# A change to a kernel

A Trainium2 kernel in raw Bass. Each change is traced through the code before it is run; then its result is given, and at the end why.

## The inputs

From the reference program:

~~~python
kernel_name = 'mk_seq_preln_d1_jaxref_r4_0d9228'
~~~

The reference program's inputs, by name, type and shape:

~~~text
L0_attn_x: float32 [2, 2048, 256]
L0_attn_Wq: float32 [256, 256]
L0_attn_bq: float32 [256]
L0_attn_Wk: float32 [256, 256]
L0_attn_bk: float32 [256]
L0_attn_Wv: float32 [256, 256]
L0_attn_bv: float32 [256]
L0_attn_Wo: float32 [256, 256]
L0_attn_bo: float32 [256]
L0_attn_nrope_freq: float32 [1]
L0_ffn_gate_w: float32 [8, 256]
L0_ffn_w_up: float32 [8, 768, 256]
L0_ffn_w_down: float32 [8, 256, 384]
L0_ffn_sg_gate: float32 [384, 256]
L0_ffn_sg_up: float32 [384, 256]
L0_ffn_sg_down: float32 [256, 384]
~~~

## The kernel

This version passes the check below. Parts that the changes do not touch are left out, as marked.

~~~python
import concourse.bass as bass
from concourse import mybir
from contextlib import ExitStack
import numpy as np
def add_ffn_kernel(nc, x, wq, bq, wk, bk, wv, bv, wo, bo, freq, gate_t, experts, out):
    F32, F16, I32, U32 = mybir.dt.float32, mybir.dt.float16, mybir.dt.int32, mybir.dt.uint32
    ALU, ACT, AX = mybir.AluOpType, mybir.ActivationFunctionType, mybir.AxisListType
    ds = bass.ds
    P = 128
    N, D = x.shape
    B, H, HD = 2, 4, 64
    T = N // B
    NT, TB = N // P, T // P
    KD = D // P
    QB = 512
    NQ = T // QB
    NK = T // P
    HP = H // 2
    NBLK = B * NQ * HP
# ... lines 20 to 26 stand in the diff
    UPW = KD * 2 * FF
    DNW = 3 * D
    EARLY = 6
# ... lines 30 to 36 stand in the diff
    ROT = 2.0 * np.pi / (T - 1)
    ctx = ExitStack()
    with ctx:
        def sb(name, shape, dt):
            return ctx.enter_context(nc.sbuf_tensor(name, shape, dt))
        def sem(name):
            return ctx.enter_context(nc.semaphore(name))
        UP16 = EARLY * UPW * 2
        QK16 = H * T
        wide = sb("wide", [P, UP16 + 4 * QK16 + 2 * TB * D], F16)
# ... lines 47 to 53 stand in the diff
        Q2 = wide[:, UP16 + 3 * QK16:UP16 + 4 * QK16].rearrange("p (h t) -> p h t", h=H)
        V = wide[:, UP16 + 4 * QK16:].bitcast(F32).rearrange("p (t d) -> p t d", t=TB)
        xres = sb("xres", [P, NT, D], F32)
        ring = sb("ring", [P, 4 * 2 * QB], F32)
        Pr = ring[:, :].rearrange("p (s h q) -> p s h q", s=4, h=2)
        accp = sb("accp", [P, 2, QB], F32)
        accd = sb("accd", [P, 2, QB], F32)
        pvraw = sb("pvraw", [P, QB], F32)
        recip = sb("recip", [P, QB], F32)
        OT = sb("OT", [P, HP, QB], F32)
        stage = sb("stage", [P, 2, CH], F32)
        wqkv = sb("wqkv", [P, 2, KD, 3 * D], F16)
        wo_sb = sb("wo_sb", [P, KD, D], F32)
        bias = sb("bias", [P, 3 * D], F32)
        bo_sb = sb("bo_sb", [P, D], F32)
        cos = sb("cos", [P, TB, RH], F32)
        sin = sb("sin", [P, TB, RH], F32)
        mt = sb("mt", [P, 2 * QB // P, P], F16)
        mx = sb("mx", [P, 2 * QB // P, T // 512], F32)
        m8 = sb("m8", [P, 2 * QB // P], F32)
        idf = sb("idf", [P, P], F32)
        idh = sb("idh", [P, P], F16)
        ones = sb("ones", [P, HD], F32)
        stats = sb("stats", [P, NT, 6], F32)
        mean = sb("mean", [P, NT], F32)
        dm = sb("dm", [P, TB], F32)
        var = sb("var", [P, TB], F32)
        rstd = sb("rstd", [P, NT], F32)
# ... lines 82 to 87 stand in the diff
        xn = [slot(0, s, D) for s in range(2)]
        xh = [slot(512, s, D).bitcast(F16).rearrange("p (a d) -> p a d", a=2) for s in range(2)]
        xT = [slot(1024, s, D).bitcast(F16).rearrange("p (a c) -> p a c", a=4) for s in range(2)]
        qk = [slot(1536, s, 2 * D) for s in range(2)]
        ra = slot(2560, 0, 256).rearrange("p (h c j) -> p h c j", h=2 * H, c=2)
# ... lines 93 to 99 stand in the diff
        iot = sb("iot", [P, SLOT_TILES + 16 + 8], F32)
# ... lines 101 to 108 stand in the diff
        def half(i):
            return banks[i].bitcast(F16)
        def spair(s):
            return psum[:, 2 * s:2 * s + 2, :]
        xtp = [half(4 + s)[:, 0:512].rearrange("p (a c) -> p a c", a=4) for s in range(2)]
        q1ps = half(6)[:, 0:512].rearrange("p (h c) -> p h c", h=H)
        qlps = half(6)[0:HD, 512:1024].rearrange("p (h c) -> p h c", h=H)
        kps = half(7)[:, 0:512].rearrange("p (h c) -> p h c", h=H)
        mtps = half(7).rearrange("p (h c) -> p h c", h=2)
        pvps = banks[6]
        def upc(m, part):
            return w_up[:, ds(m * (4 * FF) + part * 2 * FF, 2 * FF)]
        x_in = [sem(f"x_in{b}") for b in range(B)]; f_in = sem("f_in"); w_in = sem("w_in"); b_in = sem("b_in"); k_in = sem("k_in")
        pset = sem("pset"); dset = sem("dset"); aset = sem("aset"); ln_ready = sem("ln_ready")
        dch = sem("dch"); sums_done = sem("sums_done"); mom = sem("mom"); root = sem("root")
        xn_ready = sem("xn_ready"); xhi_ready = sem("xhi_ready"); xlo_ready = sem("xlo_ready")
        xtp_ready = sem("xtp_ready"); xt_ready = sem("xt_ready")
        qkv_ready = sem("qkv_ready"); qk_ready = sem("qk_ready"); v_ready = sem("v_ready")
        ra_ready = sem("ra_ready"); rope_done = sem("rope_done")
        hi_done = sem("hi_done"); qlo_done = sem("qlo_done"); tr_q = sem("tr_q"); tr_k = sem("tr_k")
        q_stored = sem("q_stored"); k_stored = sem("k_stored")
        a_ready = sem("a_ready"); max_done = sem("max_done"); m8_done = sem("m8_done")
        negm = sem("negm"); mT_ready = sem("mT_ready"); mrow = sem("mrow")
        s_ready = sem("s_ready"); exp_done = sem("exp_done"); pv_done = sem("pv_done")
        pacc = sem("pacc"); dacc = sem("dacc"); accp_free = sem("accp_free")
# ... lines 134 to 148 stand in the diff
            return not (isinstance(k, int) and k < 2)
        def schedule(e, b, *stages):
            def tick(k):
                for ahead, stage_ in stages:
                    if 0 <= k + ahead < TB:
                        stage_(b, k + ahead, (k + ahead) % 2)
            for k in range(-NORM, 0):
                tick(k)
            with e.Fori(0, (TB - NORM) // 2) as i:
                for j in range(2):
                    for ahead, stage_ in stages:
                        stage_(b, i * 2 + j + ahead, (j + ahead) % 2)
            for k in range((TB - NORM) // 2 * 2, TB):
                tick(k)
        def row_sums(dve, t):
            nc.vector.bn_stats(stats[:, ds(t, 1), :].rearrange("p a n -> p (a n)"),
                               xres[:, ds(t, 1), :].rearrange("p a d -> p (a d)")).then_inc(sums_done, 1)
        def moments(dve, t, c):
            st, mu, va = stats[:, ds(t, TB), :], mean[:, ds(t, TB)], var[:, :]
# ... lines 168 to 182 left out
        def moments_end(dve, t, c):
# ... lines 184 to 186 left out
            nc.vector.tensor_copy(rstd[:, ds(t, TB)], var[:, :]).then_inc(root, 1)
# ... lines 188 to 192 left out
        def blocks(e, b, prologue, block, last):
            n = b * (NQ * HP)
            prologue(n, b)
            block(n, b, 0, 0, (0, 1), False, None)
            with e.Fori(0, NQ - 1) as q:
                m = b * (2 * NQ - 2) + q * 2
                block(n + q * 2 + 1, b, q, 1, (q + 1, 0), False, m)
                block(n + q * 2 + 2, b, q + 1, 0, (q + 1, 1), True, m + 1)
            block(n + 2 * NQ - 1, b, NQ - 1, 1, None, False, None)
            last(n, b)
        block_ = nc.Block()
        block_.__enter__()
        @block_.sync
        def _(sp):
            for c in range(4):
                sp.dma_start(xres[:, 8 * c:8 * c + 8, :],
                             x[c * 1024:(c + 1) * 1024, :].rearrange("(t p) d -> p t d", p=P)).then_inc(x_in[c // 2], 16)
            for i, w in enumerate((wq, wk, wv)):
# ... lines 211 to 223 stand in the diff
                    sp.wait_ge(wl_done, i * 2 + j + 1)
                    sp.dma_start(stage[:, j, :], experts[:, ds((i * 2 + j + 2) * CH, CH)]).then_inc(st_in[j], 16)
        @block_.gpsimd
        def _(pool):
            pool.memset(idf[:, :], 0.0).then_inc(pset, 1)
            pool.memset(idh[:, :], 0.0).then_inc(pset, 1)
            pool.iota(jpos[:, 0:RH], pattern=[[1, RH]], base=0, channel_multiplier=0,
                      allow_small_or_imprecise_dtypes=True).then_inc(pset, 1)
            pool.iota(jpos[:, RH:RH + TB], pattern=[[P, TB]], base=0, channel_multiplier=1,
                      allow_small_or_imprecise_dtypes=True).then_inc(pset, 1)
            pool.wait_ge(pset, 4)
            for m in (idf, idh):
                pool.affine_select(out=m[:, :], in_=m[:, :], compare_op=ALU.not_equal, fill=1.0,
                                   base=0, pattern=[[-1, P]], channel_multiplier=1).then_inc(pset, 1)
            pool.memset(ones[:, :], 1.0).then_inc(pset, 1)
            pool.memset(mt[:, :, :].rearrange("p a c -> p (a c)").bitcast(U32), 0).then_inc(pset, 1)
            pool.wait_ge(pset, 8)
            pool.memset(K2[HD:P, :, :].rearrange("p a c -> p (a c)").bitcast(U32), 0).then_inc(pset, 1)
            pool.memset(Q2[HD:P, :, :].rearrange("p a c -> p (a c)").bitcast(U32), 0).then_inc(pset, 1)
            pool.wait_ge(pset, 10)
# ... lines 244 to 256 stand in the diff
            for ahead in (rope_done, pacc):
                pool.sem_inc(ahead, AHEAD)
            def none(b, k, s):
                pass
            def rope(b, k, s):
                g = b * TB + k
                X = qk[s].rearrange("p (h c j) -> p h c j", h=2 * H, c=4)[:, :, 2:4, :]
                cb = cos[:, ds(k, 1), :].unsqueeze(2).broadcast_to([P, 2 * H, 2, RH])
                sbb = sin[:, ds(k, 1), :].unsqueeze(2).broadcast_to([P, 2 * H, 2, RH])
                pool.wait_ge(qk_ready, g + 1)
                pool.wait_ge(rope_done, (g) * 2 + AHEAD)
                pool.tensor_tensor(ra, X, cb, ALU.mult).then_inc(ra_ready, 1)
                pool.tensor_tensor(rb, X, sbb, ALU.mult).then_inc(ra_ready, 1)
                pool.wait_ge(ra_ready, (g + 1) * 2)
                pool.tensor_tensor(X[:, :, 0, :], ra[:, :, 0, :], rb[:, :, 1, :], ALU.subtract).then_inc(rope_done, 1)
                pool.tensor_tensor(X[:, :, 1, :], ra[:, :, 1, :], rb[:, :, 0, :], ALU.add).then_inc(rope_done, 1)
            def prologue(n, b):
                pool.wait_ge(xn_ready, b * TB + TB)
                bo4 = bo_sb[:, :].unsqueeze(1).broadcast_to([P, 4, D])
                for c in range(4):
                    xs = xres[:, ds(b * TB + 4 * c, 4), :]
                    pool.tensor_tensor(xs, xs, bo4, ALU.add).then_inc(bo_added, 1)
            def block(n, b, q, hp, nxt, add, m):
                pool.wait_ge(accp_free, n + 1)
                for j in range(1, 13):
                    pool.wait_ge(exp_done, n * NK + j + 1)
                    if j == 1:
                        pool.tensor_tensor(accp[:, :, :], Pr[:, 0, :, :], Pr[:, 1, :, :], ALU.add).then_inc(pacc, 1)
                    else:
                        pool.wait_ge(pacc, n * 12 + j - 1 + AHEAD)
                        pool.tensor_tensor(accp[:, :, :], accp[:, :, :], Pr[:, j % 4, :, :], ALU.add).then_inc(pacc, 1)
# ... lines 288 to 290 left out
            with pool.Fori(0, B) as b:
# ... lines 292 to 294 left out
        def _(act):
            for ahead in (q_stored, pv_copied):
                act.sem_inc(ahead, AHEAD)
            act.dma_start(sm[:, 0:1], freq.rearrange("(a n) -> a n", a=1).broadcast_to([P, 1])).then_inc(f_in, 16)
            for i, v in enumerate((bq, bk, bv)):
                act.dma_start(bias[:, i * D:(i + 1) * D],
                              v.rearrange("(a n) -> a n", a=1).broadcast_to([P, D])).then_inc(b_in, 16)
            act.dma_start(bo_sb[:, :], bo.rearrange("(a n) -> a n", a=1).broadcast_to([P, D])).then_inc(b_in, 16)
# ... lines 303 to 327 left out
            def s3(b, k, s):
# ... lines 329 to 332 left out
                nc.scalar.activation(qtok[s].rearrange("p h (a c) -> p h a c", a=2),
                                     qv.unsqueeze(2).broadcast_to([P, H, 2, HD]), ACT.Copy).then_inc(hi_done, 1)
                nc.scalar.activation(ktok[s][:, :, 0:HD], kv, ACT.Copy).then_inc(hi_done, 1)
            def s3b(b, k, s):
                g = b * TB + k
                act.wait_ge(tr_q, g + 1)
                nc.scalar.activation(Q1[:, :, ds(k * P, P)], q1ps, ACT.Copy).then_inc(q_stored, 1)
                nc.scalar.activation(Q2[0:HD, :, ds(k * P, P)], qlps, ACT.Copy).then_inc(q_stored, 1)
            def none(*a):
                pass
            def block(n, b, q, hp, nxt, add, m):
                for kt in range(NK):
# ... lines 345 to 354 left out
                    if kt == 5 and m is not None:
                        act.wait_ge(st_in[1 - hp], b * ((NQ - 1) * 16) + (q + (hp == 1)) * 16)
                        nc.scalar.activation(upc(m, 0), stage[:, 1 - hp, :], ACT.Copy, scale=XS_).then_inc(wh_done, 1)
# ... lines 358 to 360 left out
            with act.Fori(0, B) as b:
# ... lines 362 to 364 left out
        def _(dve):
# ... lines 366 to 375 left out
            dve.wait_ge(pset, 4)
            link(nc.vector.tensor_scalar(jpos[:, 0:RH], jpos[:, 0:RH], sm[:, 5:6], None, ALU.mult))
            dve.wait_ge(aset, 3)
            link(nc.vector.tensor_tensor(ang, jpos[:, RH:RH + TB].unsqueeze(2).broadcast_to([P, TB, RH]),
                                         jpos[:, 0:RH].unsqueeze(1).broadcast_to([P, TB, RH]), ALU.mult))
# ... lines 381 to 399 left out
            nc.vector.sem_inc(dacc, 3)
            for ahead in (ot_ready, recip_done, k_stored, wo_added):
                dve.sem_inc(ahead, AHEAD)
            def s1(b, k, s):
# ... lines 404 to 406 left out
                nc.vector.tensor_scalar(xn[s], xres[:, ds(g, 1), :].rearrange("p a d -> p (a d)"),
                                        mean[:, ds(g, 1)], rstd[:, ds(g, 1)], ALU.subtract, ALU.mult).then_inc(xn_ready, 1)
# ... lines 409 to 412 left out
            def s2(b, k, s):
# ... lines 414 to 419 left out
                nc.vector.scalar_tensor_tensor(out=V[:, ds(k, 1), :].rearrange("p a d -> p (a d)"),
# ... lines 421 to 429 left out
            def s3b(b, k, s):
                g = b * TB + k
                dve.wait_ge(tr_k, g + 1)
                nc.vector.tensor_copy(K1[:, :, ds(k * P, P)], kps).then_inc(k_stored, 1)
                nc.vector.tensor_copy(K2[0:HD, :, ds(k * P, P)], kps[0:HD]).then_inc(k_stored, 1)
# ... lines 435 to 437 left out
            def max_col(n):
# ... lines 439 to 441 left out
                nc.vector.tensor_scalar(mt[:, :, HD:HD + 1], m8[:, :].unsqueeze(2), -1.0, None, ALU.mult).then_inc(negm, 1)
            def max_row(n, b, q, hp):
                dve.wait_ge(mT_ready, n + 1)
                nc.vector.tensor_copy(Q2[HD:HD + 1, 2 * hp:2 * hp + 2, ds(q * QB, QB)], mtps[HD:HD + 1]).then_inc(mrow, 1)
# ... lines 446 to 452 left out
            def add_out(b, q, r):
                dve.wait_ge(wo_ready, (b * NQ + q) * 2 + r + 1)
                xs = xres[:, ds(b * TB + q * 4 + 2 * r, 2), :]
                nc.vector.tensor_tensor(xs, banks[7][:, :].rearrange("p (a d) -> p a d", a=2), xs, ALU.add).then_inc(wo_added, 1)
# ... lines 457 to 461 left out
            def block(n, b, q, hp, nxt, add, m):
                for kt in range(NK):
# ... lines 464 to 484 left out
                    if kt == 12 and m is not None:
                        dve.wait_ge(wh_done, m + 1)
                        nc.vector.scalar_tensor_tensor(out=upc(m, 1), in0=stage[:, 1 - hp, :], scalar=XS_, in1=upc(m, 0),
                                                       op0=ALU.mult, op1=ALU.subtract).then_inc(wl_done, 1)
                    if kt == 14:
# ... lines 490 to 493 left out
                        nc.vector.tensor_tensor(accd[:, :, :], accd[:, :, :], accp[:, :, :], ALU.add).then_inc(dacc, 1)
                        dve.wait_ge(dacc, n * 3 + 5)
                        nc.vector.sem_inc(accp_free, 1)
                dve.wait_ge(exp_done, n * NK + 16)
                nc.vector.tensor_tensor(accd[:, :, :], accd[:, :, :], Pr[:, 3, :, :], ALU.add).then_inc(dacc, 1)
            def last(n, b):
                for j in range(4):
                    reciprocals(n + 8, j)
                normed(n + 8, 1)
                moments(dve, b * -TB + TB, b + 1)
                add_out(b, NQ - 1, 0)
                moments_end(dve, b * -TB + TB, b + 1)
                add_out(b, NQ - 1, 1)
            with dve.Fori(0, B) as b:
                schedule(dve, b, (NORM, s1), (SPLIT, s1b), (PROJ, s2), (STORE, s3b), (SPLITQK, s3))
                blocks(dve, b, prologue, block, last)
# ... lines 510 to 516 stand in the diff
                g = b * TB + k
                pe.wait_ge(xlo_ready, g + 1)
                if reused(k):
                    pe.wait_ge(xt_ready, g - 1)
                for a in range(4):
                    m = nc.tensor.transpose(xtp[s][:, a, :], xh[s][:, a // 2, (a % 2) * P:(a % 2 + 1) * P], idh[:, :])
                m.then_inc(xtp_ready, 1)
            def s2(b, k, s):
                g = b * TB + k
                pe.wait_ge(xt_ready, g + 1)
                if reused(k):
                    pe.wait_ge(v_ready, g - 1)
                parts = [(xp, wp, c) for xp, wp in ((0, 0), (0, 1), (1, 0)) for c in range(KD)]
                for o, (bank, lo, hi) in enumerate(((2 * s, 0, 2 * D), (2 * s + 1, 2 * D, 3 * D))):
                    for j, (xp, wp, c) in enumerate(parts):
                        m = nc.tensor.matmul(banks[bank][:, 0:hi - lo], xT[s][:, 2 * xp + c, :], wqkv[:, wp, c, lo:hi],
# ... lines 533 to 547 left out
            def a_mm(n, q, hp, a):
# ... lines 549 to 552 left out
                nc.tensor.matmul(banks[4 + a % 2][:, :], Q1[:, h, ds(q * QB + qt * P, P)], K1[:, h, kc * 512:(kc + 1) * 512],
# ... lines 554 to 559 left out
            def scores(n, q, hp, kt, between=None):
                for hh in range(2):
# ... lines 562 to 565 left out
                    nc.tensor.matmul(o, K1[:, h, kt * P:(kt + 1) * P], Q1[:, h, ds(q * QB, QB)], start=True, stop=False)
                    m = nc.tensor.matmul(o, K2[:, h, kt * P:(kt + 1) * P], Q2[:, h, ds(q * QB, QB)], start=False, stop=True)
# ... lines 568 to 636 left out
            with pe.Fori(0, B) as b:
# ... lines 638 to 640 left out
        xn2 = [accp[:, s // 2, s % 2 * D:(s % 2 + 1) * D] for s in range(4)]
        xf = [accd[:, s // 2, s % 2 * D:(s % 2 + 1) * D].rearrange("p (k c) -> p k c", k=KD) for s in range(4)]
        st_w = [stage[:, 0, :], stage[:, 1, :], ring[:, 0:CH], ring[:, CH:2 * CH]]
        spare = [stage[:, :, :].rearrange("p a n -> p (a n)"), OT[:, :, :].rearrange("p a n -> p (a n)"),
                 wqkv[:, :, :, :].rearrange("p a k n -> p (a k n)").bitcast(F32)]
        def col(i, n=NT * 8, o=0):
# ... lines 647 to 650 left out
        i8 = col(1).bitcast(U32).rearrange("p (t e) -> p t e", e=8)
        i8f = col(2, NT * 2).rearrange("p (t k) -> p t k", k=2)
        oh = [col(3 + k).rearrange("p (t e) -> p t e", e=8) for k in range(2)]
        m16 = col(5, 128).bitcast(F16)
# ... lines 655 to 662 left out
        posf = col(13, NT * 2).rearrange("p (k t) -> p k t", k=2)
        tcmp = col(14, SLOT_TILES * 7).rearrange("p (j e) -> p j e", e=7)
# ... lines 665 to 667 left out
        exf = col(13, SLOT_TILES, 160)
# ... lines 669 to 671 left out
        def dnc(e, part):
            return w_dn[:, ds(e * (2 * DNW), 2 * DNW)].rearrange("p (k a d) -> p k a d", k=3, a=2)[:, :, part, :]
        def source(d):
            return NE * UPW + d * DNW
        def flow(e, stages, early=None, weights=None, middle=None, rest=None):
            def tick(k, j):
                for ahead, stage_ in stages:
                    if not isinstance(k, int) or 0 <= k + ahead < NT:
# ... lines 680 to 684 left out
            with e.Fori(0, TB // 4 - 1) as i:
# ... lines 686 to 693 left out
            with e.Fori(0, TB // 4) as i:
                for j in range(4):
                    tick(i * 4 + (TB - 4 + j), j)
            for k in range(NT - 4, NT):
# ... lines 698 to 705 left out
        def _(sp):
            def piece(i, j):
                o = i * (2 * CH) + (2 * EARLY + j) * CH if j < 2 else i * (2 * DNW) + source(j - 2)
                sp.dma_start(st_w[j], experts[:, ds(o, CH)]).then_inc(w2_in[j], 16)
            for j in range(4):
                piece(0, j)
            with sp.Fori(0, LATE // 2 - 1) as i:
                for j in range(4):
                    sp.wait_ge(w2l, i * 4 + (j + 1))
                    piece(i + 1, j)
            for j in range(NE - LATE):
                sp.wait_ge(w2l, 2 * LATE - 4 + j + 1)
                sp.dma_start(st_w[j], experts[:, source(LATE + j):source(LATE + j + 1)]).then_inc(w2_in[j], 16)
        @prep.gpsimd
        def _(pool):
            def low(t, s):
                pool.wait_ge(hi2, t + 1)
                pool.tensor_tensor(xs[:, ds(t, 1), D:2 * D], xn2[s].unsqueeze(1), xs[:, ds(t, 1), 0:D],
# ... lines 724 to 726 left out
        def _(act):
            act.sem_inc(xf_ready, 4)
            def high(t, s):
                act.wait_ge(xn2_ready, t + 1)
                nc.scalar.activation(xs[:, ds(t, 1), 0:D], xn2[s].unsqueeze(1), ACT.Copy).then_inc(hi2, 1)
# ... lines 732 to 749 left out
        def _(pe):
            pe.sem_inc(lg_ready, 4)
            pe.wait_ge(g_in, 16)
# ... lines 753 to 758 left out
            def logits(t, s):
                pe.wait_ge(xf_ready, t + 5)
                for c in range(KD):
                    m = nc.tensor.matmul(banks[4][:, ds(t * 8, 8)], xf[s][:, c, :], gate[:, c, :], start=(c == 0), stop=(c == KD - 1))
# ... lines 763 to 765 left out
        def _(dve):
            def norm(t, s):
# ... lines 768 to 770 left out
                nc.vector.tensor_scalar(xn2[s], xres[:, ds(t, 1), :].rearrange("p a d -> p (a d)"),
                                        mean[:, ds(t, 1)], rstd[:, ds(t, 1)], ALU.subtract, ALU.mult).then_inc(xn2_ready, 1)
            def split(dst_low, dst_high, src, c):
                dve.wait_ge(w2h, c)
                nc.vector.scalar_tensor_tensor(out=dst_low, in0=src, scalar=XS_, in1=dst_high,
# ... lines 776 to 781 left out
                    split(dnc(d, 1), dnc(d, 0), st_w[j].rearrange("p (k d) -> p k d", k=3), i * 4 + (j + 1))
            def middle():
                moments(dve, TB, 3)
                moments_end(dve, TB, 3)
            def rest():
                for j in range(NE - LATE):
                    split(dnc(LATE + j, 1), dnc(LATE + j, 0), st_w[j].rearrange("p (k d) -> p k d", k=3), 2 * LATE + j + 1)
                dve.wait_ge(lg_ready, NT + 4)
                nc.vector.tensor_copy(lg, banks[4][:, 0:NT * 8].rearrange("p (t e) -> p t e", e=8)).then_inc(lg_kept, 1)
            flow(dve, [(4, norm)], early=lambda t: row_sums(dve, t + TB), weights=weights, middle=middle, rest=rest)
        prep.__exit__(None, None, None)
        def part(base, s, n):
            return ring[:, base + s * n:base + (s + 1) * n]
        XT = [part(0, s, 512).bitcast(F16).rearrange("p (a c t) -> p a c t", a=2, c=KD) for s in range(2)]
        SG = [part(1024, s, MT) for s in range(2)]
# ... lines 797 to 805 stand in the diff
                return t0 + i, (c0 + j) % 2, c0 + i
            def step(i, j, more=True, before=True):
                up(*at(i, j), (lambda: load(*at(i + 1, j + 1))) if more else None,
                   (lambda: (down(*at(i - 1, j - 1)), evac(*at(i - 1, j - 1)))) if before else None)
# ... lines 810 to 815 stand in the diff
                    for j in range(2):
                        step(i * 2 + (j + 2), j)
            for k in range(2 * pairs + 2, n):
                step(k, k, more=k < n - 1)
                if also:
                    also(k)
            down(*at(n - 1, n - 1)), evac(*at(n - 1, n - 1))
        def fs(s, f):
            return (s + f) % 2
        nothing = lambda *a: None
        moe = nc.Block()
# ... lines 827 to 868 stand in the diff
                    nc.scalar.activation(XT[s], half(4 + s).rearrange("p (a c t) -> p a c t", a=2, c=KD), ACT.Copy).then_inc(xte, 1)
                def up(t, s, c, mid, late_):
                    for f in range(3):
                        act.wait_ge(g_ready, c * 3 + f + 1)
                        nc.scalar.activation(SG[fs(s, f)], banks[fs(s, f)][:, 0:MT], ACT.Silu, scale=1.0 / XS_).then_inc(silu, 1)
                        act.wait_ge(h_ready, c * 3 + f + 1)
                        nc.scalar.activation(HH[s][:, f, :], HF[fs(s, f)], ACT.Copy).then_inc(hh_ready, 1)
                        if f == 0 and mid:
                            mid()
                        if f == 1 and late_:
                            late_()
                def evac(t, s, c):
# ... lines 881 to 890 stand in the diff
            tiles(act, *make(True), 0, 0, S1)
            tiles(act, *make(False), 0, S1, RT)
            tiles(act, *make(True), S1, S1 + RT, ST - S1)
        @moe.vector
        def _(dve):
            chain = [0]
            def link(ins):
                chain[0] += 1
                ins.then_inc(rch, 1)
                dve.wait_ge(rch, chain[0])
            dve.wait_ge(lg_kept, 1)
            for t in range(NT):
                nc.vector.max(v8[:, t, :], lg[:, t, :]).then_inc(top_v, 1)
            dve.wait_ge(top_v, NT)
            for t in range(NT):
                nc.vector.max_index(i8[:, t, :], v8[:, t, :], lg[:, t, :]).then_inc(top_i, 1)
            link(nc.vector.tensor_tensor(dif, v8[:, :, 1], v8[:, :, 0], ALU.subtract))
            dve.wait_ge(top_i, NT)
            link(nc.vector.tensor_copy(i8f, i8[:, :, 0:2]))
            for k in range(2):
                link(nc.vector.tensor_tensor(oh[k], iot[:, 0:8].unsqueeze(1).broadcast_to([P, NT, 8]),
                                             i8f[:, :, k:k + 1].broadcast_to([P, NT, 8]), ALU.is_equal))
# ... lines 913 to 915 left out
            link(nc.vector.tensor_copy(tot, banks[7][:, 0:NT * 8].rearrange("p (t e) -> p e t", e=8)))
            for e in range(8):
                link(nc.vector.tensor_tensor_scan(inc[:, e, :], one, tot[:, e, :], 0.0, ALU.mult, ALU.add))
            link(nc.vector.tensor_tensor(cmp, inc[:, :, NT - 1:NT].broadcast_to([P, 8, 16]),
                                         iot[:, SLOT_TILES:SLOT_TILES + 16].unsqueeze(1).broadcast_to([P, 8, 16]), ALU.is_gt))
# ... lines 921 to 923 left out
            link(nc.vector.tensor_scalar(start, start, float(MT), None, ALU.mult))
            link(nc.vector.tensor_tensor(inc, inc, tot, ALU.subtract))
            link(nc.vector.tensor_tensor(inc, inc, start.unsqueeze(2).broadcast_to([P, 8, NT]), ALU.add))
            link(nc.vector.tensor_tensor(off, banks[6][:, 0:NT * 8].rearrange("p (t e) -> p t e", e=8),
# ... lines 928 to 931 left out
            link(nc.vector.tensor_copy(pos[:, :, :], posf))
            dve.sem_inc(placed, 1)
            link(nc.vector.tensor_tensor(tcmp, iot[:, 0:SLOT_TILES].unsqueeze(2).broadcast_to([P, SLOT_TILES, 7]),
                                         endt[:, 0:7].unsqueeze(1).broadcast_to([P, SLOT_TILES, 7]), ALU.is_ge))
# ... lines 936 to 940 left out
            link(nc.vector.tensor_scalar(wts[:, 0, :], dif, XS_ ** -2, None, ALU.mult))
            link(nc.vector.tensor_tensor(wts[:, 1, :], edif, wts[:, 0, :], ALU.mult))
            dve.sem_inc(routed, 1)
            def make(shared):
                def up(t, s, c, mid, late_):
                    for f in range(3):
                        dve.wait_ge(silu, c * 3 + f + 1)
                        dve.wait_ge(u_ready, c * 3 + f + 1)
                        nc.vector.tensor_tensor(HF[fs(s, f)], banks[2 + fs(s, f)][:, 0:MT], SG[fs(s, f)], ALU.mult).then_inc(h_ready, 1)
                        dve.wait_ge(hh_ready, c * 3 + f + 1)
                        nc.vector.tensor_tensor(HL[s][:, f, :], HF[fs(s, f)], HH[s][:, f, :], ALU.subtract).then_inc(hl_ready, 1)
                        if f == 1 and late_:
                            late_()
                def evac(t, s, c):
                    if not shared:
                        return
                    dve.wait_ge(y_ready, c + 1)
                    x2 = xres[:, ds(t * 2, 2), :].rearrange("p u d -> p (u d)")
# ... lines 959 to 983 stand in the diff
                def expert(t):
                    return NE - 1 if shared else pe.value_load(exid[0:1, ds(t, 1)], min_val=0, max_val=NE - 2)
                def load(t, s, c):
                    if not shared:
                        pe.wait_ge(xr_in[s], t * 8 + (16 - 8 * s))
                    if not (isinstance(c, int) and c < 2):
                        pe.wait_ge(xte, c - 1)
# ... lines 991 to 997 stand in the diff
                    m.then_inc(xtT, 1)
                def up(t, s, c, mid, late_):
                    pe.wait_ge(xte, c + 1)
                    e = expert(t)
                    for f in range(3):
                        for gu, sm_ in ((0, g_ready), (1, u_ready)):
                            b_ = banks[2 * gu + fs(s, f)][:, 0:MT]
                            if not (isinstance(c, int) and c * 3 + f < 2):
                                pe.wait_ge((silu, h_ready)[gu], c * 3 + (f - 1))
                            j = 0
                            for wp, xp in ((0, 0), (0, 1), (1, 0)):
                                for ch in range(KD):
                                    o = ch * 4 * FF + wp * 2 * FF + gu * FF + f * P
                                    m = nc.tensor.matmul(b_, w_up[:, ds(e * (2 * UPW) + o, P)], XT[s][:, xp, ch, :],
                                                         start=(j == 0), stop=(j == 5))
# ... lines 1013 to 1018 left out
                def down(t, s, c):
                    e = expert(t)
                    pe.wait_ge(hl_ready, c * 3 + 3)
                    if not (isinstance(c, int) and c < 2):
                        pe.wait_ge(y_read, c - 1)
                    for u in range(2):
                        j = 0
                        for f in range(3):
                            for hp_, wp in ((0, 0), (0, 1), (1, 0)):
                                hx = (HH, HL)[hp_][s]
                                m = nc.tensor.matmul(banks[6 + s][:, u * D:(u + 1) * D], hx[:, f, u * P:(u + 1) * P],
                                                     w_dn[:, ds(e * (2 * DNW) + (f * 2 + wp) * D, D)], start=(j == 0), stop=(j == 8))
# ... lines 1031 to 1034 left out
            nc.tensor.matmul(banks[6][:, 0:NT * 8], tri[:, :], m16, start=True, stop=True)
            nc.tensor.matmul(banks[7][:, 0:NT * 8], oneh[:, :], m16, start=True, stop=True).then_inc(cnt, 1)
            tiles(pe, *make(True), 0, 0, S1)
            pe.wait_ge(routed, 1)
            tiles(pe, *make(False), 0, S1, RT)
            tiles(pe, *make(True), S1, S1 + RT, ST - S1)
        moe.__exit__(None, None, None)
_INS = ["x", "wq", "bq", "wk", "bk", "wv", "bv", "wo", "bo", "freq", "gate_t", "experts"]
def kernel(L0_attn_x, L0_attn_Wq, L0_attn_bq, L0_attn_Wk, L0_attn_bk, L0_attn_Wv, L0_attn_bv, L0_attn_Wo, L0_attn_bo,
# ... lines 1044 to 1049 left out
    D, P = x.shape[-1], 128
# ... lines 1051 to 1060 left out
    for name in _INS:
        a = _np.ascontiguousarray(given[name])
        arrays[f"in_{name}"] = a
        args.append(nc.dram_tensor(f"in_{name}", a.shape, _mybir.dt.from_np(a.dtype), kind="ExternalInput").ap())
    args.append(nc.dram_tensor("out_rows", (x.size // D, D), _mybir.dt.float32, kind="ExternalOutput").ap())
# ... lines 1066 to 1068 left out
~~~

## The check

Each version is built for the chip and then run in the instruction-level simulator with its race detector on. The run must end, and the outputs must be finite and agree with the reference within bounds. A version can fail by a data race, a semaphore race, a deadlock, NaN or inf, wrong values, a read of memory that it has not written, or a refusal by the build. The simulator fills memory that was never written with NaN and refuses most reads of bytes that still belong to an earlier tile. The race detector takes semaphore waits and drains, with what follows from them, as order. Queue order serves between TensorE's matmuls and transposes, except in the row-tile case below; on another engine it does not order a compute instruction's write after an earlier compute instruction's read, whatever the distance. It also counts as data races, when nothing orders them, two engines on one PSUM bank and 32-partition quadrant, reads included; two matmuls from different row tiles of one tiling mode into one bank and quadrant; and two Pool instructions in which different Q7 cores both read or both write the same 16 partitions, the cores being counted from each operand's start partition. A wait on an engine's compute instruction covers its earlier compute instructions. Most reads of SBUF or PSUM bytes last written under another tensor's name are refused, padding included.

## Change 1, to the kernel above

~~~diff
--- before.py
+++ after.py
@@ -20,7 +20,8 @@
     RH = HD // 4
     EPS = 1e-5
     AHEAD = 1
-    GS = 16
+    ROW = 2 + 2 * D
+    GS = 4
     WS = 16.0
     XS_ = 32.0
     NE, FF = 9, 384
@@ -30,7 +31,7 @@
     CH = 2 * FF
     MT = 256
     SHARED_TILES = N // MT
-    S1 = 8
+    S1 = 10
     SLOT_TILES = 2 * N // MT + 7
     SDT = (10000.0 - (1.0 - 17 / 100.0) * 10000.0) * 2.0
     MINB = (1.0 - 17 / 100.0) * 10000.0
@@ -47,7 +48,8 @@
         UPC, DNC = NE * UPW * 2, NE * DNW * 2
         w_up = wide[:, 0:UPC]
         w_dn = wide[:, UPC:UPC + DNC]
-        xs = wide[:, UPC + DNC:UPC + DNC + NT * 2 * D].rearrange("p (t n) -> p t n", t=NT)
+        xrow = wide[:, UPC + DNC:UPC + DNC + NT * ROW].rearrange("p (t n) -> p t n", t=NT)
+        xs = xrow[:, :, 2:ROW]
         K1 = wide[:, UP16:UP16 + QK16].rearrange("p (h t) -> p h t", h=H)
         K2 = wide[:, UP16 + QK16:UP16 + 2 * QK16].rearrange("p (h t) -> p h t", h=H)
         Q1 = wide[:, UP16 + 2 * QK16:UP16 + 3 * QK16].rearrange("p (h t) -> p h t", h=H)
@@ -82,6 +84,7 @@
         sm = sb("sm", [P, 8], F32)
         jpos = sb("jpos", [P, RH + TB], F32)
         ang = stage[:, 0, 0:TB * RH].rearrange("p (t j) -> p t j", t=TB)
+        empty_ids = stage[:, 1, 0:SLOT_TILES * MT // P].bitcast(U32)
         wst = ring[:, 0:KD * 3 * D].rearrange("p (k n) -> p k n", k=KD)
         def slot(base, s, n):
             return ring[:, base + s * n:base + (s + 1) * n]
@@ -93,7 +96,8 @@
         rb = slot(2816, 0, 256).rearrange("p (h c j) -> p h c j", h=2 * H, c=2)
         qtok = [slot(3072, s, 256).bitcast(F16).rearrange("p (h c) -> p h c", h=H) for s in range(2)]
         ktok = [slot(3584, s, 256).bitcast(F16).rearrange("p (h c) -> p h c", h=H) for s in range(2)]
-        zt = sb("zt", [P, 2 * D], F16)
+        zt = sb("zt", [P, ROW], F16)
+        ids = sb("ids", [P, 2, 2], U32)
         gate = sb("gate", [P, KD, 8], F32)
         tri = sb("tri", [P, P], F16)
         oneh = sb("oneh", [P, P], F16)
@@ -101,8 +105,8 @@
         pos = sb("pos", [P, 2, NT], U32)
         wts = sb("wts", [P, 2, NT], F32)
         exid = sb("exid", [P, SLOT_TILES], I32)
-        slots = nc.dram_tensor("slots", (SLOT_TILES * MT, 2 * D), F16, kind="Internal").ap()
-        ydram = nc.dram_tensor("ydram", (SLOT_TILES * MT, D), F32, kind="Internal").ap()
+        slots = nc.dram_tensor("slots", (SLOT_TILES * MT, ROW), F16, kind="Internal").ap()
+        ytok = nc.dram_tensor("ytok", (2 * N + SLOT_TILES * MT, D), F32, kind="Internal").ap()
         qlo = [accp[:, s, 0:128].bitcast(F16).rearrange("p (h c) -> p h c", h=H) for s in range(2)]
         psum = ctx.enter_context(nc.psum_tensor("psum", [P, 8, 512], F32))
         banks = [psum[:, i, :] for i in range(8)]
@@ -134,15 +138,15 @@
         den_ready = sem("den_ready"); recip_done = sem("recip_done"); pv_copied = sem("pv_copied")
         ot_ready = sem("ot_ready"); wo_ready = sem("wo_ready"); wo_added = sem("wo_added")
         bo_added = sem("bo_added"); st_in = [sem(f"st_in{s}") for s in range(2)]; wh_done = sem("wh_done"); wl_done = sem("wl_done")
-        z_out = sem("z_out"); done = sem("done"); g_in = sem("g_in")
+        z_out = sem("z_out"); e_out = sem("e_out"); done = sem("done"); g_in = sem("g_in")
         st2 = sem("st2"); rs2 = sem("rs2"); xn2_ready = sem("xn2_ready"); hi2 = sem("hi2"); lo2 = sem("lo2")
         t2_ready = sem("t2_ready"); xf_ready = sem("xf_ready"); lg_ready = sem("lg_ready"); top_v = sem("top_v")
         top_i = sem("top_i"); lg_kept = sem("lg_kept"); rch = sem("rch"); cnt_in = sem("cnt_in"); cnt = sem("cnt"); ew = sem("ew")
         placed = sem("placed"); routed = sem("routed"); w2_in = [sem(f"w2_in{s}") for s in range(4)]; w2h = sem("w2h"); w2l = sem("w2l")
-        scat = sem("scat"); xr_in = [sem(f"xr_in{s}") for s in range(2)]; xtT = sem("xtT"); xte = sem("xte")
+        scat = [sem(f"scat{h}") for h in range(2)]; xr_in = [sem(f"xr_in{s}") for s in range(2)]; xtT = sem("xtT"); xte = sem("xte")
         g_ready = sem("g_ready"); u_ready = sem("u_ready"); silu = sem("silu"); h_ready = sem("h_ready")
         hh_ready = sem("hh_ready"); hl_ready = sem("hl_ready"); y_ready = sem("y_ready"); y_read = sem("y_read")
-        y_out = [sem(f"y_out{s}") for s in range(2)]; gat = [sem(f"gat{s}") for s in range(GS)]
+        y_out = [sem(f"y_out{s}") for s in range(2)]; gat = [sem(f"gat{s}") for s in range(GS)]; ids_set = sem("ids_set"); ids_kept = sem("ids_kept")
         comb1 = sem("comb1"); comb2 = sem("comb2")
         NORM, SPLIT, TURNX, PROJ, SPLITQK, STORE = 5, 4, 3, 2, 1, 0
         def reused(k):
@@ -211,13 +215,18 @@
                 sp.dma_start(wst[:, :, i * D:(i + 1) * D], w.rearrange("(k p) n -> p k n", p=P)).then_inc(w_in, 16)
             sp.dma_start(wo_sb[:, :, :], wo.rearrange("(k p) n -> p k n", p=P)).then_inc(k_in, 16)
             sp.dma_start(gate[:, :, :], gate_t.rearrange("(k p) e -> p k e", p=P)).then_inc(g_in, 16)
-            sp.wait_ge(pset, 12)
+            sp.wait_ge(pset, 13)
             zrows = slots.rearrange("(c n p) d -> c p n d", p=P, n=13)
             for c in range(SLOT_TILES * MT // P // 13):
-                sp.dma_start(zrows[c], zt[:, :].unsqueeze(1).broadcast_to([P, 13, 2 * D])).then_inc(z_out, 16)
+                sp.dma_start(zrows[c], zt[:, :].unsqueeze(1).broadcast_to([P, 13, ROW])).then_inc(z_out, 16)
+            sp.wait_ge(z_out, 16 * 6)
+            sp.dma_start(slots[:, 0:2].rearrange("(c p) n -> p c n", p=P),
+                         empty_ids.bitcast(F16).rearrange("p (c n) -> p c n", n=2)).then_inc(e_out, 16)
             for i in range(2):
                 if i == 0:
                     sp.wait_ge(dch, 8)
+                else:
+                    sp.wait_ge(e_out, 16)
                 sp.dma_start(stage[:, i, :], experts[:, i * CH:(i + 1) * CH]).then_inc(st_in[i], 16)
             with sp.Fori(0, EARLY - 1) as i:
                 for j in range(2):
@@ -244,13 +253,14 @@
             pool.memset(K2[HD:HD + 1, :, :].rearrange("p a c -> p (a c)"), 1.0).then_inc(pset, 1)
             pool.wait_ge(pset, 11)
             pool.memset(zt[:, :].bitcast(U32), 0).then_inc(pset, 1)
+            pool.iota(empty_ids, pattern=[[P, SLOT_TILES * MT // P]], base=2 * N, channel_multiplier=1).then_inc(pset, 1)
             pool.memset(tri[:, :], 1.0).then_inc(pset, 1)
             pool.memset(oneh[:, :], 1.0).then_inc(pset, 1)
             pool.iota(iot[:, 0:SLOT_TILES], pattern=[[1, SLOT_TILES]], base=0, channel_multiplier=0,
                       allow_small_or_imprecise_dtypes=True).then_inc(pset, 1)
             pool.iota(iot[:, SLOT_TILES:SLOT_TILES + 16], pattern=[[MT, 16]], base=0, channel_multiplier=0,
                       allow_small_or_imprecise_dtypes=True).then_inc(pset, 1)
-            pool.wait_ge(pset, 16)
+            pool.wait_ge(pset, 17)
             pool.affine_select(out=tri[:, :], in_=tri[:, :], compare_op=ALU.is_gt, fill=0.0,
                                base=0, pattern=[[1, P]], channel_multiplier=-1).then_inc(pset, 1)
             pool.sem_inc(accp_free, 1)
@@ -510,7 +520,7 @@
         @block_.tensor
         def _(pe):
             pe.sem_inc(den_ready, AHEAD)
-            pe.wait_ge(pset, 17)
+            pe.wait_ge(pset, 18)
             pe.wait_ge(ln_ready, 1)
             pe.wait_ge(k_in, 16)
             def s1(b, k, s):
@@ -797,9 +807,11 @@
         HF = [part(1536, s, MT) for s in range(2)]
         HH = [part(2048, s, 384).bitcast(F16).rearrange("p (f t) -> p f t", f=3) for s in range(2)]
         HL = [part(2816, s, 384).bitcast(F16).rearrange("p (f t) -> p f t", f=3) for s in range(2)]
-        xr = [accp[:, s, :].bitcast(F16).rearrange("p (u n) -> p u n", u=2) for s in range(2)]
+        xr = [stage[:, :, :].rearrange("p a n -> p (a n)").bitcast(F16)[:, s * 2 * ROW:(s + 1) * 2 * ROW]
+              .rearrange("p (u n) -> p u n", u=2) for s in range(2)]
         ys = [accd[:, s, :].rearrange("p (u d) -> p u d", u=2) for s in range(2)]
-        gbuf = wide[:, UPC + DNC:UPC + DNC + GS * 2 * D].bitcast(F32)[:, 0:GS * D].rearrange("p (s d) -> p s d", s=GS)
+        gbuf = [wide[:, UPC + DNC + s * 8 * D:UPC + DNC + (s + 1) * 8 * D].bitcast(F32)
+                .rearrange("p (t k d) -> p t k d", t=2, k=2) for s in range(GS)]
         ST, RT = SHARED_TILES, SLOT_TILES
         def tiles(e, load, up, down, evac, t0, c0, n, also=None):
             def at(i, j):
@@ -810,6 +822,8 @@
             load(*at(0, 0))
             step(0, 0, before=False)
             step(1, 1)
+            if also:
+                also(1)
             pairs = 0 if also else (n - 3) // 2
             if pairs:
                 with e.Fori(0, pairs) as i:
@@ -827,42 +841,73 @@
         moe.__enter__()
         @moe.sync
         def _(sp):
-            sp.wait_ge(scat, 16 * 2 * NT)
+            for h in range(2):
+                sp.wait_ge(scat[h], 16 * 2 * (NT // 2))
             for j in range(2):
                 sp.dma_start(xr[j], slots[j * MT:(j + 1) * MT, :].rearrange("(u p) n -> p u n", p=P)).then_inc(xr_in[j], 16)
             def rows_in(i, j):
-                sp.wait_ge(xtT, i * 2 + (S1 + j + 1))
+                sp.wait_ge(ids_kept, i * 2 + (j + 1))
                 sp.dma_start(xr[j], slots[ds((i * 2 + j + 2) * MT, MT), :].rearrange("(u p) n -> p u n", p=P)).then_inc(xr_in[j], 16)
             with sp.Fori(0, RT // 2 - 1) as i:
                 rows_in(i, 0), rows_in(i, 1)
             rows_in(RT // 2 - 1, 0)
-            for c in range(8):
-                sp.wait_ge(comb2, 4 * c + 4)
-                sp.dma_start(out[c * 512:(c + 1) * 512, :].rearrange("(t p) d -> p t d", p=P),
-                             xres[:, 4 * c:4 * c + 4, :]).then_inc(done, 16)
-            sp.wait_ge(done, 128)
+            sp.wait_ge(xtT, S1 + RT)
+            for s in range(2):
+                sp.wait_ge(y_out[s], 32 * ((RT + 1 - s) // 2))
+            for c in range(ST + GS):
+                if c >= GS:
+                    g = c - GS
+                    sp.wait_ge(comb2, 2 * g + 2)
+                    sp.dma_start(out[g * MT:(g + 1) * MT, :].rearrange("(t p) d -> p t d", p=P),
+                                 xres[:, 2 * g:2 * g + 2, :]).then_inc(done, 16)
+                if c < ST:
+                    sp.dma_start(gbuf[c % GS], ytok[c * 2 * MT:(c + 1) * 2 * MT, :]
+                                 .rearrange("(t p k) d -> p t k d", p=P, k=2)).then_inc(gat[c % GS], 16)
+            sp.wait_ge(done, 16 * ST)
         @moe.gpsimd
         def _(pool):
-            pool.wait_ge(placed, 1)
-            pool.wait_ge(z_out, 16 * 6)
-            for t in range(NT):
-                for k in range(2):
-                    pool.indirect_dma_start(out=slots, out_offset=bass.IndirectOffsetOnAxis(ap=pos[:, k, t:t + 1], axis=0),
-                                            in_=xs[:, t, :], in_offset=None).then_inc(scat, 16)
-            pool.wait_ge(xte, S1 + RT)
-            pool.wait_ge(y_out[0], 16 * (RT // 2 + RT % 2) + 16)
-            pool.wait_ge(y_out[1], 16 * (RT // 2) + 16)
-            for t in range(NT):
-                for k in range(2):
-                    i = 2 * t + k
-                    if i >= GS:
-                        pool.wait_ge(comb1 if k == 0 else comb2, (i - GS) // 2 + 1)
-                    pool.indirect_dma_start(out=gbuf[:, i % GS, :], out_offset=None, in_=ydram,
-                                            in_offset=bass.IndirectOffsetOnAxis(ap=pos[:, k, t:t + 1], axis=0)).then_inc(gat[i % GS], 16)
+            pool.wait_ge(e_out, 16)
+            ids_of = wide[:, UPC + DNC:UPC + DNC + NT * ROW].bitcast(U32).rearrange("p (t n) -> p t n", t=NT)[:, :, 0]
+            TH = NT // 2
+            for k in range(2):
+                for h in range(2):
+                    if k:
+                        pool.wait_ge(scat[h], 16 * TH)
+                    pool.iota(ids_of[:, h * TH:(h + 1) * TH], pattern=[[2 * P, TH]], base=h * TH * 2 * P + k,
+                              channel_multiplier=2).then_inc(ids_set, 1)
+                    pool.wait_ge(ids_set, 2 * k + h + 1)
+                    if k == 0 and h == 0:
+                        pool.wait_ge(placed, 1)
+                    for t in range(h * TH, (h + 1) * TH):
+                        pool.indirect_dma_start(out=slots, out_offset=bass.IndirectOffsetOnAxis(ap=pos[:, k, t:t + 1], axis=0),
+                                                in_=xrow[:, t, :], in_offset=None).then_inc(scat[h], 16)
+            def keep_ids(t, s, loads, stores):
+                pool.wait_ge(xtT, t + (S1 + 1))
+                pool.wait_ge(xr_in[s], loads)
+                if stores is not None:
+                    pool.wait_ge(y_out[s], stores)
+                pool.tensor_tensor(ids[:, s, :].unsqueeze(2), xr[s][:, :, 0:2].bitcast(U32), xr[s][:, :, 0:2].bitcast(U32),
+                                   ALU.max).then_inc(ids_kept, 1)
+            def products_out(s):
+                for u in range(2):
+                    pool.indirect_dma_start(out=ytok, out_offset=bass.IndirectOffsetOnAxis(ap=ids[:, s, u:u + 1], axis=0),
+                                            in_=ys[s][:, u, :], in_offset=None).then_inc(y_out[s], 16)
+            def tile_out(t, s, loads, stores):
+                pool.wait_ge(y_read, t + (S1 + 1))
+                pool.wait_ge(ids_kept, t + 1)
+                keep_ids(t + 1, 1 - s, loads, stores)
+                products_out(s)
+            keep_ids(0, 0, 16, None)
+            tile_out(0, 0, 16, None)
+            with pool.Fori(0, RT // 2 - 1) as i:
+                for j in range(2):
+                    tile_out(i * 2 + (j + 1), 1 - j, i * 16 + 32, i * 32 + 32)
+            tile_out(RT - 2, 1, 16 * (RT // 2 + 1), 32 * (RT // 2))
+            pool.wait_ge(y_read, S1 + RT)
+            pool.wait_ge(ids_kept, RT)
+            products_out(0)
         @moe.scalar
         def _(act):
-            for s in range(2):
-                act.sem_inc(y_out[s], 16)
             def make(shared):
                 def load(t, s, c):
                     act.wait_ge(xtT, c + 1)
@@ -881,10 +926,8 @@
                     if shared:
                         return
                     act.wait_ge(y_ready, c + 1)
-                    act.wait_ge(y_out[s], t * 8 - 8 * s + 16)
+                    act.wait_ge(ids_kept, t + 1)
                     nc.scalar.activation(ys[s], banks[6 + s].rearrange("p (u d) -> p u d", u=2), ACT.Copy).then_inc(y_read, 1)
-                    act.wait_ge(y_read, c + 1)
-                    act.dma_start(ydram[ds(t * MT, MT), :].rearrange("(u p) d -> p u d", p=P), ys[s]).then_inc(y_out[s], 16)
                 return load, up, nothing, evac
             act.wait_ge(rch, 1)
             nc.scalar.activation(edif, dif, ACT.Exp).then_inc(ew, 1)
@@ -959,25 +1002,25 @@
                     nc.vector.scalar_tensor_tensor(out=x2, in0=banks[6 + s], scalar=XS_ ** -2, in1=x2,
                                                    op0=ALU.mult, op1=ALU.add).then_inc(y_read, 1)
                 return nothing, up, nothing, evac
-            def combine(i):
-                dve.wait_ge(y_read, S1 + RT if i < 2 * S1 // 4 else ST + RT)
-                for t in range(4 * i, 4 * i + 4):
-                    for k in range(2):
-                        g = 2 * t + k
-                        dve.wait_ge(gat[g % GS], 16 * (g // GS + 1))
+            def combine(g):
+                dve.wait_ge(y_read, S1 + RT if g < S1 else g + RT + 1)
+                dve.wait_ge(gat[g % GS], 16 * (g // GS + 1))
+                for k in range(2):
+                    for u in range(2):
+                        t = 2 * g + u
                         if k:
                             dve.wait_ge(comb1, t + 1)
-                        nc.vector.scalar_tensor_tensor(out=xres[:, t, :], in0=gbuf[:, g % GS, :], scalar=wts[:, k, t:t + 1],
+                        nc.vector.scalar_tensor_tensor(out=xres[:, t, :], in0=gbuf[g % GS][:, u, k, :], scalar=wts[:, k, t:t + 1],
                                                        in1=xres[:, t, :], op0=ALU.mult, op1=ALU.add).then_inc(comb2 if k else comb1, 1)
-            with_tile = {3: 0, 5: 1, 6: 2, 7: 3}
+            with_tile = {1: (0, 1), 2: (2, 3), 3: (4, 5, 6), 4: (7, 8), 5: (9, 10)}
             def beside(k):
-                if k in with_tile:
-                    combine(with_tile[k])
+                for g in with_tile.get(k, ()):
+                    combine(g)
             tiles(dve, *make(True), 0, 0, S1)
             tiles(dve, *make(False), 0, S1, RT)
             tiles(dve, *make(True), S1, S1 + RT, ST - S1, beside)
-            for i in range(len(with_tile), NT // 4):
-                combine(i)
+            for g in range(11, ST):
+                combine(g)
         @moe.tensor
         def _(pe):
             def make(shared):
@@ -991,7 +1034,7 @@
                     for a in range(2):
                         for ch in range(KD):
                             for u in range(2):
-                                src = xs[:, ds(t * 2 + u, 1), :].rearrange("p a n -> p (a n)") if shared else xr[s][:, u, :]
+                                src = xs[:, ds(t * 2 + u, 1), :].rearrange("p a n -> p (a n)") if shared else xr[s][:, u, 2:ROW]
                                 o = a * D + ch * P
                                 j = (a * KD + ch) * 2 + u
                                 m = nc.tensor.transpose(half(4 + s)[:, j * P:(j + 1) * P], src[:, o:o + P], idh[:, :])
~~~

### Trace

1. Hunks in order.
 - Constants: ROW=514, GS 16→4, S1 8→10.
 - `wide`: `xrow` is 32 rows of 514; `xs` is its columns 2:514.
 - `empty_ids` is a view of `stage[:,1,0:78]`; `zt` grows to ROW; `ids` is a new [P,2,2] U32.
 - DRAM: `slots` gets ROW columns; `ytok` replaces `ydram`.
 - Semaphores: `e_out`, `scat[2]`, `ids_set`, `ids_kept`; `gat` shrinks to four.
 - Setup: an extra Pool iota moves pset counts to 13/17/18; SP stores the ids of empty rows.
 - MoE: `xr` moves from `accp` to `stage`; `gbuf` becomes four [P,2,2,256] tiles; `tiles` gets `also(1)`.
 - SP, Pool, ACT evac, DVE combine and the PE source are rewritten.

2. Space in `wide`. UP16=18432, QK16=8192, so the total is 18432+32768+8192=59392 F16. `xrow` begins at 27648+13824=41472 and ends at 41472+16448=57920. It fits. `gbuf` ends at 41472+8192=49664. `xr` needs 2·1028=2056 F16 of stage's 3072. `zt` and `ids` add 20 bytes per partition.

3. pset. Pool counts: idf, idh, two iotas (4), two selects (6), ones, mt (8), K2, Q2 (10), K2 ones (11), zt (12), `empty_ids` (13), tri, oneh (15), two iot (17), tri select (18). SP waits 13, Pool waits 17 and PE waits 18, matching. The visible DVE wait is 4, unaffected.

4. Empty ids. `zrows` has 78/13=6 stores, z_out reaches 96, and SP waits 96 before overwriting columns 0:2. Row c·128+p gets 8192+128c+p, which is its row number plus 2N. Could these bits be NaN as F16? The largest is 18175=0x46FF, below 0x7C00, with a zero high half; token ids are at most 0x1FFF. No. `stage[:,1]` is reloaded only after `sp.wait_ge(e_out, 16)`. Whether left-out trig lines use `stage[:,1]` is not printed.

5. Scatter. `ids_of`: 16448 F16 are 8224 words, 257 per row, word 0 of each. Value (16h+tt)·256+2p+k = 2·token+k. For k=1 the iota could overwrite ids still being read; `pool.wait_ge(scat[h], 16 * TH)` is 256, exactly the 16 DMAs of that half, with no later one issued on that semaphore. ids_set waits 1,2,3,4 precede the DMAs. PE reads only columns 2:514 of those rows, so bytes are disjoint. Pool waits e_out before scattering, ordering the zero and id stores too.

6. `xr` in `stage`. Router temporaries `col(i)` live in `spare`, whose first part is stage. `i8`, `i8f`, `oh` and `m16` are col(1) to col(5). Does the first load overwrite live ones? SP waits both scat at 512, and the scatters follow `placed`, given after `posf` is converted; oh, i8f and m16 are used before that. What follows `placed` uses `tcmp` col(14), `exf` col(13), `dif`, `edif`, `endt`. The columns of the last three are in left-out lines, so nothing is claimed for them.

7. Loads. Tiles 0 and 1 go first; `rows_in(i,j)` waits ids_kept 2i+j+1 and loads tile 2i+j+2. i runs 0..17, giving tiles 2..37, then tile 38. `keep_ids(t)` waits xtT ≥ t+11, so PE has finished with the slot, and Pool's own read is the increment. S1=10 is even, so slot s=t%2 still holds; PE waits xr_in t·8+16−8s: 16,16,32,32. Right.

8. Pool chain. keep(0,0,16). tile_out(0): y_read 11, ids_kept 1, keep(1,1,16), products slot 0. i=0,j=0: t=1, keep(2, slot 0, 32, y_out[0]≥32). i=0,j=1: t=2, keep(3, slot 1, 32, 32). i=8,j=0: t=17, keep(18, slot 0): tenth load=160=8·16+32; nine earlier tiles=288=8·32+32. End: tile_out(37,1,320,608): tile 38 is load 20 and tiles 0..36 even are 19·32=608. Last products wait y_read 49 and ids_kept 39. Each `ids` rewrite follows the y_out wait; each DMA follows its ids_kept wait.

9. ACT evac lost its y_out wait. Could it overwrite `ys[s]` in flight? `act.wait_ge(ids_kept, t + 1)` follows keep_ids(t), which waited on y_out of tile t−2. It closes. y_out now starts at zero because both sem_inc went.

10. Deadlock? Evac(t) needs keep(t), which needs y_read of t−1 and xtT of t, both earlier. PE load(t+2) in step t+1 needs row load t+2, then keep(t), then evac(t−1), whose down was in step t. No cycle.

11. y_read changes owner at c=10 and c=49. ACT's c=10 evac follows PE's down(10), which needs hl_ready of c=10, issued by DVE after its evac of c=9. At c=49, DVE needs HH from ACT after evac(48). Increments are ordered.

12. Pool operands. `xr[s][:, :, 0:2].bitcast(U32)` is [P,2,1], row step 514 even, start even; matches `ids[:, s, :].unsqueeze(2)`. Everything is in SBUF. Pool's ordinary path computes in fp32, and ids below 2^24 survive max exactly. All operands start at partition 0.

13. Product scatter. `ys[:,u]` row p is slot row u·128+p, as is the id. Empty rows go to 8192+r, below 18176, and ids are unique, so all 8192 token rows of ytok are written, and no index leaves the tensor.

14. Final gathers. SP waits xtT 49, y_out[0] 32·20=640, y_out[1] 32·19=608. gbuf covers xrow's F16 elements up to 8192; shared tiles 10..15 read from row 20, offset 10280. Scatter reads were completed by the scat waits. Chunk row t·256+2p+k is token t·128+p, choice k. Reuse of gbuf[c%4] waits comb2 ≥ 2(c−4)+2, the last read of it. `done` ends at 256.

15. Combine. The third call has six tiles; also(1) gives 0,1, then 2,3; 4–6; 7,8; 9,10; afterwards 11–15. g=10 waits y_read 50, tile 10's evac, done in step 1. g=15 waits 55 after the final evac. gat waits 16·(g//4+1) match; comb1 ≥ t+1 precedes each k=1. SP, not DVE, issues gathers, whose sources are complete after routed work, so no loop of waits.

16. PE source. `xs[:, ds(..,1), :].rearrange("p a n -> p (a n)")` now merges a size-one dimension of step 514 with 512 elements. The addresses are well defined; whether the builder merges it is not shown, and the Trainium skill does not say.

17. Forecast: no printed line yields a fault. The riskiest access is Pool's id read from `xr` while slots recycle, closed by `sp.wait_ge(ids_kept, i * 2 + (j + 1))` and the y_out wait in `keep_ids`. Residual risk lies in unseen column placements and the size-one merge. It is expected to pass.

Verdict before the run: it passes the check (chance of passing: 77 in 100).

### Result

The version was refused by the build.

~~~text
AssertionError: tensor_tensor on nc.gpsimd: max on dt.uint32 tiles is rejected by neuron-cc (NCC_EBIR039 "Integer operation max with dtype uint32 not supported on Pool engine"): the neuron-cc build used here keeps 32-bit integer compares, max and min on the Vector engine by policy (the compiler back end's canOpExecuteOnPool), not for want of a Pool datapath; use nc.vector.tensor_tensor, and revisit this check if neuron-cc changes that policy
  line 1109, in kernel: add_ffn_kernel(nc, *args)
  line 867, in add_ffn_kernel: @moe.gpsimd
  line 900, in _: keep_ids(0, 0, 16, None)
  line 889, in keep_ids: pool.tensor_tensor(ids[:, s, :].unsqueeze(2), xr[s][:, :, 0:2].bitcast(U32), xr[s][:, :, 0:2].bitcast(U32),
~~~

## Why change 1 failed

Another version passed the same check. Against the failing version:

~~~diff
--- before.py
+++ after.py
@@ -886,8 +886,8 @@
                 pool.wait_ge(xr_in[s], loads)
                 if stores is not None:
                     pool.wait_ge(y_out[s], stores)
-                pool.tensor_tensor(ids[:, s, :].unsqueeze(2), xr[s][:, :, 0:2].bitcast(U32), xr[s][:, :, 0:2].bitcast(U32),
-                                   ALU.max).then_inc(ids_kept, 1)
+                pool.tensor_tensor(ids[:, s, :].unsqueeze(2), xr[s][:, :, 0:2].bitcast(U32),
+                                   zt[:, 0:4].bitcast(U32).unsqueeze(2), ALU.add).then_inc(ids_kept, 1)
             def products_out(s):
                 for u in range(2):
                     pool.indirect_dma_start(out=ytok, out_offset=bass.IndirectOffsetOnAxis(ap=ids[:, s, u:u + 1], axis=0),
~~~

The builder stops at the first `keep_ids(0, 0, 16, None)`. That function issues, on the Pool engine, `pool.tensor_tensor(ids[:, s, :].unsqueeze(2), xr[s][:, :, 0:2].bitcast(U32), xr[s][:, :, 0:2].bitcast(U32), ALU.max)`. `ids` is declared U32 and both inputs are bitcast to U32, so this is an integer `max` on Pool, which the builder rejects under NCC_EBIR039. The rule that decides the case comes from the message, which calls it a policy of the neuron-cc build (32-bit integer compares, max and min stay on the Vector engine) and not a missing datapath. No program exists, so no semaphore count or address matters to this result.

The repair keeps the copy on Pool but replaces the second input with `zt[:, 0:4].bitcast(U32).unsqueeze(2)` and the operation with `ALU.add`. Four F16 elements are two U32 words, so the shape is [P, 2, 1] like the other operands. `zt` is cleared by `pool.memset(zt[:, :].bitcast(U32), 0)`, so the sum is the id itself. The Trainium skill's page "GPSIMD Engine Reference" says a Pool add whose inputs and output share one 32-bit integer dtype is an exact wrapping add. That is a legal instruction with the same result, so the repair cures the fault; the version with it passed.

The trace in hindsight. Step 12 went wrong. It asked whether the operands were legal, checked shape, memory and start partition, and then wrote "Pool's ordinary path computes in fp32, and ids below 2^24 survive max exactly." That settles the value and assumes that the operation is accepted for the dtype; the pair `ALU.max` and U32 on Pool was never put to the question. The printed lines showed that pair in full, though not the rule against it: `ids = sb("ids", [P, 2, 2], U32)`, `bitcast(U32)` on both inputs, `pool.tensor_tensor` and `ALU.max`. The kernel's earlier printed `pool.tensor_tensor` calls run on F32 tiles or on the F16 split, so this integer form was new. The skill pages name add as an exact 32-bit integer operation on Pool, which was reason to doubt max.

Step 17 then wrote "no printed line yields a fault", which was false. It singled out this very read of the ids from `xr`, but only for slot recycling, and did not ask whether the instruction would be accepted. The size-one merge doubted in step 16 also stands in the version that passed.

To carry over. When a change adds a Pool `tensor_tensor` on 32-bit integer tiles, check the operation together with dtype and engine, not only shapes and value range: the build refuses uint32 max on Pool, while an all-uint32 add is accepted and exact.
